# A change to a kernel

A Trainium2 kernel in raw Bass. Each change is traced through the code before it is run; then its result is given, and at the end why.

## The inputs

From the reference program:

~~~python
kernel_name = 'mk_recurrent_d1_jaxref_r8_5989d0'
_drawn_inputs = setup_inputs
def setup_inputs(seed: int=0):
    np.random.seed(seed)
    _w = jnp.asarray
    def _L0_attn_setup():
        import jax, jax.numpy as jnp
        import numpy as np
        import math
        B, S, DM = (1, 256, 512)
        H, HKV, HD = (32, 8, 128)
        EPS = 1e-06
        NEG_INF = -1e+30
        def _alibi_slopes(n_heads: int) -> np.ndarray:
            start = 2 ** (-2 ** (-(math.log2(n_heads) - 3)))
            return np.array([start * start ** i for i in range(n_heads)], dtype=np.float32)
        def _rmsnorm(t, w):
            tf = t.astype(jnp.float32)
            inv = jax.lax.rsqrt(jnp.mean(tf * tf, axis=-1, keepdims=True) + EPS)
            return (tf * inv * w).astype(t.dtype)
        key = jax.random.key(seed)
        ks = jax.random.split(key, 5)
        std = 0.02
        return {'x': jax.random.normal(ks[0], (B, S, DM), dtype=jnp.float32), 'Wq': jax.random.normal(ks[1], (H * HD, DM), dtype=jnp.float32) * std, 'Wk': jax.random.normal(ks[2], (HKV * HD, DM), dtype=jnp.float32) * std, 'Wv': jax.random.normal(ks[3], (HKV * HD, DM), dtype=jnp.float32) * std, 'Wo': jax.random.normal(ks[4], (H * HD, DM), dtype=jnp.float32).T * (std / math.sqrt(2 * 32)), 'q_norm_w': jnp.ones((HD,), dtype=jnp.float32), 'k_norm_w': jnp.ones((HD,), dtype=jnp.float32)}
    _L0_attn_in = _L0_attn_setup()
    def _L0_ffn_setup():
        import jax, jax.numpy as jnp
        import numpy as np
        ALPHA = 32
        R = 16
        SCALING = ALPHA / R
        key = jax.random.key(seed)
        k1, k2, k3, k4 = jax.random.split(key, 4)
        B_, S, D = (4, 256, 512)
        H, r, O = (8, R, 512)
        x = jax.random.normal(k1, (B_, S, D), dtype=jnp.float32)
        A = jax.random.normal(k2, (H, r, D), dtype=jnp.float32) * 0.02
        Bm = jax.random.normal(k3, (H, O, r), dtype=jnp.float32) * 0.02
        Wr = jax.random.normal(k4, (H, D), dtype=jnp.float32) * 0.02
        br = jnp.zeros((H,), dtype=jnp.float32)
        return {'x': x, 'A': A, 'B': Bm, 'Wr': Wr, 'br': br}
    _L0_ffn_in = _L0_ffn_setup()
    _d = {'L0_attn_x': _L0_attn_in['x'], 'L0_attn_Wq': _L0_attn_in['Wq'], 'L0_attn_Wk': _L0_attn_in['Wk'], 'L0_attn_Wv': _L0_attn_in['Wv'], 'L0_attn_Wo': _L0_attn_in['Wo'], 'L0_attn_q_norm_w': _L0_attn_in['q_norm_w'], 'L0_attn_k_norm_w': _L0_attn_in['k_norm_w'], 'L0_ffn_A': _L0_ffn_in['A'], 'L0_ffn_B': _L0_ffn_in['B'], 'L0_ffn_Wr': _L0_ffn_in['Wr'], 'L0_ffn_br': _L0_ffn_in['br']}
    _x0 = _d['L0_attn_x']
    _d['L0_attn_x'] = jax.random.normal(jax.random.fold_in(jax.random.key(seed), 1), (2, 512, 512), dtype=_x0.dtype)
    del _x0
    return _d
def setup_inputs(seed=0):
    import zlib
    import numpy as np
    out = dict(_drawn_inputs(seed))
    spreads = {'L0_attn_q_norm_w': (1.0, 0.6), 'L0_attn_k_norm_w': (1.0, 0.6), 'L0_ffn_br': (0.0, 0.8)}
    factors = {'L0_attn_Wq': 8.0,
     'L0_attn_Wk': 8.0,
     'L0_attn_Wv': 8.0,
     'L0_attn_Wo': 8.0,
     'L0_ffn_A': 8.0,
     'L0_ffn_B': 8.0,
     'L0_ffn_Wr': 8.0}
    for name, (base, spread) in spreads.items():
        noise = np.random.default_rng([zlib.crc32(name.encode()), seed]).standard_normal(out[name].shape)
        drawn = base * np.exp(spread * noise) if base else spread * noise
        out[name] = jnp.asarray(drawn.astype(out[name].dtype))
    for name, factor in factors.items():
        out[name] = (out[name] * factor).astype(out[name].dtype)
    return out
~~~

## The kernel

This version passes the check below. Parts that the changes do not touch are left out, as marked.

~~~python
from contextlib import ExitStack
import numpy as np
import concourse.bass as bass
from concourse import mybir
F32 = mybir.dt.float32
F32R = mybir.dt.float32r
ALU = mybir.AluOpType
ACT = mybir.ActivationFunctionType
AX = mybir.AxisListType
P = 128
BATCH, SEQ, DM = 2, 512, 512
HEADS, GROUPS, HD = 32, 8, 128
HPG = HEADS // GROUPS
QB = SEQ // P
BLOCKS = BATCH * QB
UNITS = GROUPS * BLOCKS
KC = DM // P
QW = HPG * HD
NORMED = HPG + 1
QK = NORMED * HD
QKV = QK + HD
EXPERTS, RANK = 8, 16
LOW = EXPERTS * RANK
AW = 256
FFN_SCALE = 2.0 * EXPERTS
# ... lines 26 to 31 stand in the diff
ADDS = {2: (0,), 5: (1,), 6: (2,), 7: (3, 4), 8: (6,), 9: (7,)}
ADDS_AT_END = {7: (5,)}
SILU_SLOT = 3
# ... lines 35 to 38 left out
C_END = C_FACTOR + GROUPS * NORMED
def constants():
# ... lines 41 to 43 left out
    c = np.zeros((P, C_END), np.float32)
# ... lines 45 to 48 left out
    f = np.ones((GROUPS, NORMED))
    f[:, :HPG] = -1.0 / (slopes.astype(np.float64).reshape(GROUPS, HPG) * math.sqrt(HD))
# ... lines 51 to 59 left out
PER_HEAD = counter([HPG] * BLOCKS)
# ... lines 61 to 65 left out
def build(nc, x, wqkv, wo, aw, bt, br, qkw, consts, y):
    with ExitStack() as ctx:
# ... lines 68 to 75 left out
        qkw_sb = sb("qkw_sb", [2])
        br_sb = sb("br_sb", [EXPERTS])
        x_sb = sb("x_sb", [BLOCKS, DM])
        xt_hi, xt_lo = (sb(f"xt_{p}", [KC, BLOCKS * P], F32R) for p in ("hi", "lo"))
        w_raw = sb("w_raw", [KC, QKV])
        w_hi, w_lo = (sb(f"w_{p}", [KC, QKV], F32R) for p in ("hi", "lo"))
        wo_raw = sb("wo_raw", [HPG, DM])
        wo_hi, wo_lo = (sb(f"wo_{p}", [HPG, DM], F32R) for p in ("hi", "lo"))
# ... lines 84 to 91 left out
        probs = sb("probs", [HPG, SEQ])
        pt_hi, pt_lo = (sb(f"pt_{p}", [QB, HPG * P], F32R) for p in ("hi", "lo"))
# ... lines 94 to 111 left out
        logit_max = sb("logit_max", [2])
        route = sb("route", [2, EXPERTS])
        route_sum = sb("route_sum", [2])
# ... lines 115 to 122 stand in the diff
        qkv_ps = psum("qkv_ps", [2, 512])
        score_ps = psum("score_ps", [2, 512])
        turn_ps = psum("turn_ps", [2, 512])
        mix_ps = psum("mix_ps", [512])
        mixed = mix_ps[:, :].rearrange("p (h n) -> p h n", h=HPG)
        out_ps = psum("out_ps", [512])
        qkv_flat = qkv_ps[:, :, :].rearrange("p a n -> p (a n)")
        v_ps = qkv_flat[:, QK:QKV]
# ... lines 131 to 138 stand in the diff
        ffn_loaded = sem("ffn_loaded")
        bt_loaded = sem("bt_loaded")
        w_first = [sem(f"w_first{c}") for c in range(KC)]
# ... lines 142 to 153 left out
        xt_lo_done = sem("xt_lo_done")
        aw_zeroed = sem("aw_zeroed")
# ... lines 156 to 164 left out
        lt_lo_done = sem("lt_lo_done")
# ... lines 166 to 186 left out
        qk_lo_ready = sem("qk_lo_ready")
        scores_ready = sem("scores_ready")
        scores_taken = sem("scores_taken")
        biased_ready = sem("biased_ready")
        exp_ready = sem("exp_ready")
        recip_ready = sem("recip_ready")
        probs_ready = sem("probs_ready")
# ... lines 194 to 209 left out
        def pipeline(eng, slot):
            with eng.Fori(0, GROUPS - 1) as g:
                for t in range(2, BLOCKS + 2):
                    slot(g, t, GROUPS)
            for t in range(2, BLOCKS + 2):
                slot(GROUPS - 1, t, 1)
# ... lines 216 to 225 left out
            return 0 <= t < BLOCKS * left
        block = ctx.enter_context(nc.Block())
        @block.sync
# ... lines 229 to 245 stand in the diff
            with sp.Fori(0, GROUPS - 1) as g:
                sp.wait_ge(w_lo_done, g * KC + KC)
                sp.dma_start(w_raw[:, :, :].rearrange("p c n -> p (c n)"), wqkv[bass.ds(g + 1, 1)].rearrange("a p n -> p (a n)")).then_inc(w_loaded, 16)
                sp.wait_ge(wo_lo_done, g * HPG + HPG)
                sp.dma_start(wo_raw[:, :, :].rearrange("p c n -> p (c n)"), wo[bass.ds(g + 1, 1)].rearrange("a p n -> p (a n)")).then_inc(wo_loaded, 16)
            for t in range(BLOCKS):
                if t < BLOCKS - 1:
                    sp.wait_ge(y_ready, t + 1)
                else:
                    sp.wait_ge(last_y_ready, 1)
                sp.dma_start(y[t * P:(t + 1) * P, :], acc[:, t, :]).then_inc(stored, 16)
            sp.wait_ge(stored, 16 * BLOCKS)
        @block.gpsimd
        def _(pool):
# ... lines 260 to 262 left out
            def inverse_std(t):
                pool.wait_ge(var_done, t + 1)
                nc.gpsimd.tensor_tensor(rstd[:, t:t + 1], var_eps[:, t:t + 1], minus_half[:, 0:1], ALU.pow).then_inc(rstd_done, 1)
            def split_w(group):
                for c in range(KC):
# ... lines 268 to 275 stand in the diff
            def inverse_rms(g, u):
                pool.wait_ge(mean_sq_ready, ONE(g, u, 1))
                nc.gpsimd.tensor_tensor(inv_rms[:, :], mean_sq[:, :], minus_half[:, 0:NORMED],
                                        ALU.pow).then_inc(inv_rms_ready, 1)
            def finish_y(m):
# ... lines 281 to 283 left out
                pool.wait_ge(acc_ready, 1 + ONE(GROUPS - 1, m, 1))
# ... lines 285 to 293 left out
            def slot(g, t, left):
# ... lines 295 to 298 left out
                if t % BLOCKS == 0 and here(t, left):
                    split_wo(g + t // BLOCKS)
# ... lines 301 to 304 left out
                        for m in ADDS.get(s, ()) + ADDS_AT_END.get(s, ()):
                            if t > SILU_SLOT and m < BLOCKS - 1:
                                finish_y(m)
# ... lines 308 to 324 stand in the diff
                    nc.scalar.activation(w_hi[:, c, :], w_raw[:, c, :], ACT.Copy).then_inc(w_hi_done, 1)
            def split_first_w(chunks):
# ... lines 327 to 335 stand in the diff
                nc.scalar.activation(xt_hi[:, :, t * P:(t + 1) * P],
                                     turn_ps[:, t % 2, :].rearrange("p (c n) -> p c n", c=KC),
                                     ACT.Copy).then_inc(xt_hi_done, 1)
            def route_exp(p):
                act.wait_ge(logits_done, 2 * p + 2)
                for b in range(2):
                    nc.scalar.activation(route[:, b, :], logits[:, b, :], ACT.Exp, bias=logit_max[:, b:b + 1], scale=-1.0,
                                         accum_out=route_sum[:, b:b + 1]).then_inc(route_done, 1)
            def turned_low_hi(p):
                act.wait_ge(low_turned, p + 1)
                nc.scalar.activation(lt_hi[:, p % 2, :, :], lt_ps[p], ACT.Copy).then_inc(lt_hi_done, 1)
            def keep_gate_in(t):
                act.wait_ge(gate_in_done, t + 1)
                nc.scalar.activation(gate[:, t, :], ffn_ps[t % 2][:, :], ACT.Copy, scale=FFN_SCALE).then_inc(gate_in_kept, 1)
            def gates():
                nc.scalar.activation(gate[:, :, :], gate[:, :, :], ACT.Silu).then_inc(gate_done, 1)
            def exponentials(g, t, heads):
                n = keys_of(t) * P
                for h in heads:
                    act.wait_ge(biased_ready, PER_HEAD(g, t, h + 1))
                    nc.scalar.activation(probs[:, h, 0:n], probs[:, h, 0:n], ACT.Exp, bias=neg_max[:, h:h + 1],
                                         scale=-1.0, accum_out=total[:, h:h + 1]).then_inc(exp_ready, 1)
# ... lines 358 to 360 left out
            def turned_qk_hi(g, u):
                t, b, ui = u - 1, u // QB % BATCH, u % QB
                q_ps, k_ps = turn_ps[:, turn_slot(t, 0), :], turn_ps[:, turn_slot(t, 1), 0:P]
                act.wait_ge(qk_turned, TWO(g, u, 1))
                nc.scalar.activation(q_hi[:, :] if ui > 0 else q_full[:, :], q_ps, ACT.Copy, scale=qkw_sb[:, 0:1]).then_inc(qk_hi_ready, 1)
                act.wait_ge(qk_turned, TWO(g, u, 2))
                if ui == 0:
                    nc.scalar.activation(k_full[:, :], k_ps, ACT.Copy, scale=qkw_sb[:, 1:2]).then_inc(k_full_ready, 1)
                nc.scalar.activation(k_hi[:, b, ui * P:(ui + 1) * P], k_ps, ACT.Copy, scale=qkw_sb[:, 1:2]).then_inc(qk_hi_ready, 1)
            def square_qk(g, u):
                act.wait_ge(qkv_ready, ONE(g, u, 1))
                nc.scalar.activation(squares[:, :, :].rearrange("p h d -> p (h d)"), qkv_flat[:, 0:QK],
                                     ACT.Square).then_inc(squares_ready, 1)
            def value_hi(g, u):
                nc.scalar.activation(v_hi[:, u // QB % BATCH, u % QB, :], v_ps, ACT.Copy).then_inc(v_hi_ready, 1)
            def turned_hi(g, t, j):
                act.wait_ge(probs_turned, PER_KEY_BLOCK(g, t, j + 1))
                nc.scalar.activation(pt_hi[:, j, :], turn_ps[:, turn_slot(t, 2 + j), :], ACT.Copy).then_inc(pt_hi_ready, 1)
            def slot(g, t, left):
                i = t % QB
                if here(t, left):
                    exponentials(g, t, range(0, 2))
                if here(t - 1, left):
                    mixed_hi(g, t - 1, left)
                if here(t, left):
                    exponentials(g, t, range(2, HPG))
                if here(t + 1, left):
                    turned_qk_hi(g, t + 1)
                split = held_back(t, left)
                if here(t + 2, left) and not split:
                    square_qk(g, t + 2)
                if here(t, left):
                    for j in range(min(2, i + 1)):
                        turned_hi(g, t, j)
                if here(t + 2, left):
                    if split:
                        square_qk(g, t + 2)
                        turned_hi(g, t, 2)
                    value_hi(g, t + 2)
                if here(t, left):
                    for j in range(3 if split else 2, i + 1):
                        turned_hi(g, t, j)
                if t % BLOCKS == BLOCKS - 3 and here(t + 3, left):
                    split_w(g + 1)
                if t % BLOCKS == 0 and here(t, left):
                    act.wait_ge(out_ready, ONE(g, t - 1, 1))
                    split_wo(g + t // BLOCKS)
                if left == 1 and t == SILU_SLOT:
                    gates()
            split_first_w(range(0, 1))
# ... lines 411 to 470 stand in the diff
                dve.wait_ge(bn_done, t + 1)
                nc.vector.bn_aggr(moments[:, t, :], bn[:, t, :]).then_inc(moments_done, 1)
                dve.wait_ge(moments_done, t + 1)
                nc.vector.tensor_scalar(var_eps[:, t:t + 1], moments[:, t, 1:2], LN_EPS, None, ALU.add).then_inc(var_done, 1)
            def normalize_x(t):
                dve.wait_ge(rstd_done, t + 1)
                nc.vector.tensor_scalar(x_sb[:, t, :], x_sb[:, t, :], moments[:, t, 0:1], rstd[:, t:t + 1],
                                        ALU.subtract, ALU.mult).then_inc(xn_done, 1)
            def split_first_w(c):
                dve.wait_ge(w_hi_done, c + 1)
                nc.vector.tensor_tensor(w_lo[:, c, :], w_raw[:, c, :], w_hi[:, c, :].bitcast(F32),
                                        ALU.subtract).then_inc(w_lo_done, 1)
            def turned_x_lo(t):
                dve.wait_ge(xt_hi_done, t + 1)
                nc.vector.tensor_tensor(xt_lo[:, :, t * P:(t + 1) * P],
                                        turn_ps[:, t % 2, :].rearrange("p (c n) -> p c n", c=KC),
                                        xt_hi[:, :, t * P:(t + 1) * P].bitcast(F32), ALU.subtract).then_inc(xt_lo_done, 1)
            def router_logits(p):
                dve.wait_ge(low_done, p + 1)
                for b in range(2):
                    nc.vector.tensor_tensor_reduce(logits[:, b, :], low_ps[p % 2][:, b, LOW:LOW + EXPERTS], br_sb[:, :],
                                                   -1.0, HUGE, ALU.add, ALU.min, logit_max[:, b:b + 1]).then_inc(logits_done, 1)
            def scale_low(p):
                dve.wait_ge(route_done, 2 * p + 2)
                nc.vector.reciprocal(route_inv[:, :], route_sum[:, :]).then_inc(route_inv_done, 1)
                dve.wait_ge(route_inv_done, p + 1)
                for b in range(2):
                    nc.vector.scalar_tensor_tensor(
                        out=low[:, p % 2, b, :].rearrange("p (e r) -> p e r", e=EXPERTS),
                        in0=low_ps[p % 2][:, b, 0:LOW].rearrange("p (e r) -> p e r", e=EXPERTS), scalar=route_inv[:, b:b + 1],
                        in1=route[:, b, :].unsqueeze(2).broadcast_to([P, EXPERTS, RANK]),
                        op0=ALU.mult, op1=ALU.mult).then_inc(low_scaled, 1)
            def turned_low_lo(p):
                dve.wait_ge(lt_hi_done, p + 1)
                nc.vector.tensor_tensor(lt_lo[:, p % 2, :, :], lt_ps[p], lt_hi[:, p % 2, :, :].bitcast(F32),
                                        ALU.subtract).then_inc(lt_lo_done, 1)
            def set_slope(g, t):
                if t > 0:
                    dve.wait_ge(biased_ready, PER_HEAD(g, t, 0))
# ... lines 510 to 517 left out
            def bias(g, t, h):
                n = keys_of(t) * P
                dve.wait_ge(scores_ready, PER_HEAD(g, t, h + 1))
                dve.sem_inc(scores_taken, 1)
                nc.vector.tensor_tensor_reduce(
                    probs[:, h, 0:n], score_ps[:, h % 2, 0:n], cst[:, C_DIST + SEQ - n:C_DIST + SEQ],
                    slope[:, h:h + 1], HUGE, ALU.add, ALU.min, neg_max[:, h:h + 1]).then_inc(biased_ready, 1)
            def normalize_probs(g, t):
                n = keys_of(t) * P
                for h in range(0, HPG, 2):
                    dve.wait_ge(exp_ready, PER_HEAD(g, t, h + 2))
                    nc.vector.reciprocal(recip[:, h:h + 2], total[:, h:h + 2]).then_inc(recip_ready, 1)
                    dve.wait_ge(recip_ready, TWO(g, t, h // 2 + 1))
                    for hh in (h, h + 1):
                        nc.vector.tensor_scalar(probs[:, hh, 0:n], probs[:, hh, 0:n], recip[:, hh:hh + 1], None,
                                                ALU.mult).then_inc(probs_ready, 1)
            def turned_qk_lo(g, u):
                t, b, ui = u - 1, u // QB % BATCH, u % QB
                ks = slice(ui * P, (ui + 1) * P)
                q_ps, k_ps = turn_ps[:, turn_slot(t, 0), :], turn_ps[:, turn_slot(t, 1), 0:P]
                if ui > 0:
                    dve.wait_ge(qk_hi_ready, TWO(g, u, 1))
                    nc.vector.scalar_tensor_tensor(out=q_lo[:, :], in0=q_ps, scalar=qkw_sb[:, 0:1], in1=q_hi[:, :].bitcast(F32),
                                                   op0=ALU.mult, op1=ALU.subtract).then_inc(qk_lo_ready, 1)
                dve.wait_ge(qk_hi_ready, TWO(g, u, 2))
                nc.vector.scalar_tensor_tensor(out=k_lo[:, b, ks], in0=k_ps, scalar=qkw_sb[:, 1:2], in1=k_hi[:, b, ks].bitcast(F32),
                                               op0=ALU.mult, op1=ALU.subtract).then_inc(qk_lo_ready, 1)
# ... lines 545 to 548 left out
            def mean_square(g, u):
                dve.wait_ge(squares_ready, ONE(g, u, 1))
                nc.vector.tensor_reduce(sums[:, :], squares[:, :, :], AX.X, ALU.add).then_inc(sums_ready, 1)
                dve.wait_ge(sums_ready, ONE(g, u, 1))
                nc.vector.tensor_scalar(mean_sq[:, :], sums[:, :], 1.0 / HD, RMS_EPS, ALU.mult, ALU.add).then_inc(mean_sq_ready, 1)
            def value_lo(g, u):
                b, ui = u // QB % BATCH, u % QB
                dve.wait_ge(v_hi_ready, ONE(g, u, 1))
                nc.vector.tensor_tensor(v_lo[:, b, ui, :], v_ps, v_hi[:, b, ui, :].bitcast(F32), ALU.subtract).then_inc(v_lo_ready, 1)
            def normalize_qk(g, u):
                dve.wait_ge(inv_rms_ready, ONE(g, u, 1))
                dve.wait_ge(factor_set, g + (u // BLOCKS + 1))
                nc.vector.tensor_tensor(inv[:, :], inv_rms[:, :], factor[:, :], ALU.mult).then_inc(inv_ready, 1)
                dve.wait_ge(inv_ready, ONE(g, u, 1))
                nc.vector.tensor_tensor(qk_norm[:, :, :], qkv_flat[:, 0:QK].rearrange("p (h d) -> p h d", h=NORMED),
                                        inv[:, :].unsqueeze(2).broadcast_to([P, NORMED, HD]), ALU.mult).then_inc(qk_norm_ready, 1)
            def turned_lo(g, t, j):
                dve.wait_ge(pt_hi_ready, PER_KEY_BLOCK(g, t, j + 1))
                nc.vector.tensor_tensor(pt_lo[:, j, :], turn_ps[:, turn_slot(t, 2 + j), :], pt_hi[:, j, :].bitcast(F32),
                                        ALU.subtract).then_inc(pt_lo_ready, 1)
# ... lines 569 to 578 left out
            def slot(g, t, left):
# ... lines 580 to 582 left out
                if here(t, left):
                    for h in range(HPG):
                        bias(g, t, h)
                    normalize_probs(g, t)
                if here(t + 1, left):
                    turned_qk_lo(g, t + 1)
# ... lines 589 to 593 left out
                if here(t + 2, left) and not split:
                    if (t + 2) % BLOCKS == 0:
                        set_factor(g, t + 2)
                    mean_square(g, t + 2)
                if here(t, left):
                    for j in range(min(2, i + 1)):
                        turned_lo(g, t, j)
                if here(t + 2, left):
                    if split:
                        mean_square(g, t + 2)
                        turned_lo(g, t, 2)
                    value_lo(g, t + 2)
                    if split and i == 3:
                        turned_lo(g, t, 3)
                    normalize_qk(g, t + 2)
                if here(t, left) and not split:
                    for j in range(2, i + 1):
                        turned_lo(g, t, j)
                if left == 1:
                    for m in ADDS_AT_END.get(t, ()):
                        add_out(g, m, left)
            moments_of(0)
# ... lines 616 to 693 stand in the diff
        def _(pe):
            def three(out, a_hi, a_lo, b_hi, b_lo, start, stop):
                pe.matmul(out, a_hi, b_hi, start=start, stop=False)
                pe.matmul(out, a_hi, b_lo, start=False, stop=False)
                return pe.matmul(out, a_lo, b_hi, start=False, stop=stop)
            def project(g, t, chunks=range(KC)):
                m = t % BLOCKS
                rows = slice(m * P, (m + 1) * P)
                if 0 in chunks:
# ... lines 703 to 705 left out
                    if t < 2:
                        pe.wait_ge(xt_lo_done, t + 1)
                for c in chunks:
                    if m == 0:
                        pe.wait_ge(w_lo_done, (g + t // BLOCKS) * KC + (c + 1))
                    for bank, lo, hi in ((0, 0, QW), (1, QW, QKV)):
                        last = three(qkv_ps[:, bank, 0:hi - lo], xt_hi[:, c, rows], xt_lo[:, c, rows],
                                     w_hi[:, c, lo:hi], w_lo[:, c, lo:hi], c == 0, c == KC - 1)
                if KC - 1 in chunks:
# ... lines 715 to 724 stand in the diff
                    tr = pe.transpose(turn_ps[:, t % 2, c * P:(c + 1) * P], x_sb[:, t, c * P:(c + 1) * P], ident)
                tr.then_inc(xt_turned, 1)
            def low_ranks(p):
# ... lines 728 to 731 left out
                pe.wait_ge(xt_lo_done, 2 * p + 2)
                for b in range(2):
                    rows = slice((2 * p + b) * P, (2 * p + b + 1) * P)
                    for c in range(KC):
                        last = three(low_ps[p % 2][:, b, :], xt_hi[:, c, rows], xt_lo[:, c, rows],
                                     aw_hi[:, c, :], aw_lo[:, c, :], c == 0, c == KC - 1)
# ... lines 738 to 745 stand in the diff
            def gate_in(t):
                if t == 0:
                    pe.wait_ge(ffn_lo_done, 2)
                pe.wait_ge(lt_lo_done, t // 2 + 1)
                if t % 4 >= 2:
                    pe.wait_ge(gate_in_kept, t - 1)
                a = t // 2 % 2
                three(ffn_ps[t % 2][:, :], lt_hi[:, a, t % 2, :], lt_lo[:, a, t % 2, :], bt_hi[:, :], bt_lo[:, :],
                      True, True).then_inc(gate_in_done, 1)
            def scores(g, t, h):
                n, hs, b = keys_of(t) * P, slice(h * HD, (h + 1) * HD), t // QB % BATCH
                if h == 0:
                    pe.wait_ge(qk_lo_ready, K_AND_Q_LO(g, t + 1, 0))
                    if t % QB == 0:
# ... lines 760 to 767 stand in the diff
                else:
                    last = three(out, q_hi[:, hs], q_lo[:, hs], k_hi[:, b, 0:n], k_lo[:, b, 0:n], True, True)
                last.then_inc(scores_ready, 1)
            def turn_q(g, u):
# ... lines 772 to 782 stand in the diff
                else:
                    pe.wait_ge(pt_lo_ready, PER_KEY_BLOCK(g, t, -1))
                for h in range(HPG):
                    tr = pe.transpose(turn_ps[:, turn_slot(t, 0), h * P:(h + 1) * P], qk_norm[:, h, :], ident)
                tr.then_inc(qk_turned, 1)
            def turn_k(g, u):
                t = u - 1
                if t > 0:
                    pe.wait_ge(pt_lo_ready, PER_KEY_BLOCK(g, t, 0))
                pe.transpose(turn_ps[:, turn_slot(t, 1), 0:P], qk_norm[:, HPG, :], ident).then_inc(qk_turned, 1)
            def turn_probs(g, t, j, left):
# ... lines 794 to 800 stand in the diff
                        pe.wait_ge(qk_lo_ready, K_AND_Q_LO(g, t + 2, j - 1))
                else:
                    pe.wait_ge(pt_lo_ready, PER_KEY_BLOCK(g, t, 0))
                if j == 0:
                    pe.wait_ge(probs_ready, PER_HEAD(g, t, HPG))
                for h in range(HPG):
                    tr = pe.transpose(turn_ps[:, turn_slot(t, 2 + j), h * P:(h + 1) * P], probs[:, h, j * P:(j + 1) * P], ident)
                tr.then_inc(probs_turned, 1)
            def mix(g, u, j):
# ... lines 810 to 817 left out
                last = three(mix_ps[:, :], v_hi[:, b, j, :], v_lo[:, b, j, :], pt_hi[:, j, :], pt_lo[:, j, :], j == 0, j == i)
                if j == i:
                    last.then_inc(mix_ready, 1)
            def out(g, u, heads, left):
                hi, lo = o_parts(u, left)
                bank = out_bank(u, left)
                if 0 in heads:
# ... lines 825 to 827 left out
                    elif left == 1 and u in (3, 4):
                        pe.wait_ge(qk_norm_ready, UNITS)
                        pe.wait_ge(v_lo_ready, UNITS)
                    elif left == 1 and u >= 5:
# ... lines 832 to 834 left out
                for h in heads:
                    if u % BLOCKS == 0:
                        pe.wait_ge(wo_lo_done, (g + u // BLOCKS) * HPG + (h + 1))
                    last = three(bank, hi[:, h, :], lo[:, h, :], wo_hi[:, h, :], wo_lo[:, h, :], h == 0, h == HPG - 1)
                if HPG - 1 in heads:
                    last.then_inc(out_ready, 1)
            def slot(g, t, left):
                i, before = t % QB, (t - 1) % QB
                if here(t, left):
                    scores(g, t, 0)
                    if before == QB - 1:
                        scores(g, t, 1)
                if here(t - 1, left):
                    if before == QB - 1:
                        mix(g, t - 1, before - 1)
                        if here(t + 1, left):
                            turn_q(g, t + 1)
                    mix(g, t - 1, before)
                if here(t, left) and before < QB - 1:
                    scores(g, t, 1)
                if here(t + 1, left) and before < QB - 1:
                    turn_q(g, t + 1)
                if here(t, left):
                    scores(g, t, 2)
                if here(t + 1, left):
                    turn_k(g, t + 1)
                if here(t, left):
                    scores(g, t, 3)
                due = t - 1 if left > 1 else OUT_LATE.get(t)
                if here(t + 2, left):
                    project(g, t + 2, range(KC - 1 if held_back(t, left) else KC))
                if left == 1 and t in OUT_EARLY:
                    out(g, OUT_EARLY[t], range(HPG), left)
                if here(t, left):
                    turn_probs(g, t, 0, left)
                    if i >= 1:
                        turn_probs(g, t, 1, left)
                if due is not None:
                    out(g, due, range(0, 3), left)
                elif held_back(t, left):
                    project(g, t + 2, range(KC - 1, KC))
                elif t == BLOCKS - 1:
                    out(g, OUT_LAST, range(0, 2), left)
                if here(t, left) and i >= 2:
                    turn_probs(g, t, 2, left)
                if due is not None:
                    out(g, due, range(3, HPG), left)
                if here(t, left):
                    for j in range(min(i, 2)):
                        mix(g, t, j)
                        if j == 0 and i >= 3:
                            turn_probs(g, t, 3, left)
# ... lines 887 to 939 stand in the diff
def kernel(L0_attn_x, L0_attn_Wq, L0_attn_Wk, L0_attn_Wv, L0_attn_Wo, L0_attn_q_norm_w, L0_attn_k_norm_w,
           L0_ffn_A, L0_ffn_B, L0_ffn_Wr, L0_ffn_br):
    import concourse.bacc as bacc
    from concourse.bass_utils import run_bass_kernel_spmd
    def by_group(w, heads):
        return np.asarray(w).reshape(GROUPS, heads * HD, KC, P).transpose(0, 3, 2, 1)
    wqkv = np.concatenate([by_group(L0_attn_Wq, HPG), by_group(L0_attn_Wk, 1), by_group(L0_attn_Wv, 1)], axis=3)
    wo = np.asarray(L0_attn_Wo).reshape(DM, GROUPS, HPG, HD).transpose(1, 3, 2, 0)
    aw = np.concatenate([np.asarray(L0_ffn_A).reshape(LOW, DM), np.asarray(L0_ffn_Wr)], axis=0)
    aw = aw.reshape(LOW + EXPERTS, KC, P).transpose(2, 1, 0)
    arrays = {
        "x": np.asarray(L0_attn_x).reshape(BLOCKS * P, DM),
        "wqkv": wqkv.reshape(GROUPS, P, KC * QKV),
        "wo": wo.reshape(GROUPS, P, HPG * DM),
        "aw": aw.reshape(P, KC * (LOW + EXPERTS)),
        "bt": np.asarray(L0_ffn_B).transpose(0, 2, 1).reshape(LOW, DM),
        "br": np.broadcast_to(np.asarray(L0_ffn_br), (P, EXPERTS)),
        "qkw": np.stack([np.asarray(L0_attn_q_norm_w), np.asarray(L0_attn_k_norm_w)], axis=1),
# ... lines 958 to 966 left out
~~~

## The check

Each version is built for the chip and then run in the instruction-level simulator with its race detector on. The run must end, and the outputs must be finite and agree with the reference within bounds. A version can fail by a data race, a semaphore race, a deadlock, NaN or inf, wrong values, a read of memory that it has not written, or a refusal by the build. The simulator fills memory that was never written with NaN and refuses most reads of bytes that still belong to an earlier tile.

## Change 1, to the kernel above

~~~diff
--- before.py
+++ after.py
@@ -26,6 +26,7 @@
 LN_EPS, RMS_EPS = 1e-5, 1e-6
 MASKED = 1e30
 HUGE = 3e38
+WARMING = 9
 OUT_EARLY = {4: 1, 6: 3, 7: 5}
 OUT_LATE = {5: 2, 6: 4}
 OUT_LAST = 6
@@ -115,8 +116,8 @@
         route_inv = sb("route_inv", [2])
         low = probs[:, 0:2, 2 * P:4 * P].rearrange("p a (s l) -> p a s l", s=2)
         aw_raw = sb("aw_raw", [KC, LOW + EXPERTS])
-        aw_hi = pt_hi[:, 0:2, :].rearrange("p a (b n) -> p (a b) n", b=2)
-        aw_lo = pt_lo[:, 0:2, :].rearrange("p a (b n) -> p (a b) n", b=2)
+        aw_hi = wo_hi[:, 2:HPG, :].rearrange("p a (b n) -> p (a b) n", b=2)
+        aw_lo = wo_lo[:, 2:HPG, :].rearrange("p a (b n) -> p (a b) n", b=2)
         lt_hi = pt_hi[:, 2, :].rearrange("p (a s n) -> p a s n", a=2, s=2)
         lt_lo = pt_lo[:, 2, :].rearrange("p (a s n) -> p a s n", a=2, s=2)
         bt_raw = gate[:, BLOCKS - 1, :]
@@ -131,8 +132,7 @@
         last_out_ps = {3: qkv_ps[:, 0, :], 4: qkv_ps[:, 1, :], 6: qkv_ps[:, 0, :], 7: qkv_ps[:, 1, :]}
         ffn_ps = [mix_ps, out_ps]
         low_ps = [b[:, :].rearrange("p (s n) -> p s n", s=2) for b in ffn_ps]
-        lt_ps = [t.rearrange("p (s n) -> p s n", s=2) for t in
-                 (score_ps[:, 0, 0:2 * P], score_ps[:, 1, 0:2 * P], turn_ps[:, 0, 0:2 * P], turn_ps[:, 1, 0:2 * P])]
+        lt_ps = [score_ps[:, b, 0:2 * P].rearrange("p (s n) -> p s n", s=2) for b in (0, 0, 0, 1)]
         x_loaded = [sem(f"x_loaded{t}") for t in range(BLOCKS)]
         ident_loaded = sem("ident_loaded")
         small_loaded = sem("small_loaded")
@@ -229,17 +229,24 @@
         def _(sp):
             def load_x(t):
                 sp.dma_start(x_sb[:, t, :], x[t * P:(t + 1) * P, :]).then_inc(x_loaded[t], 16)
+            def load_w(c):
+                sp.dma_start(w_raw[:, c, :], wqkv[0:1, :, c * QKV:(c + 1) * QKV].rearrange("a p n -> p (a n)")).then_inc(w_first[c], 16)
             load_x(0)
+            load_w(0)
             sp.dma_start(ident, consts[:, C_IDENT:C_DIST]).then_inc(ident_loaded, 16)
-            for c in range(KC):
-                sp.dma_start(w_raw[:, c, :], wqkv[0:1, :, c * QKV:(c + 1) * QKV].rearrange("a p n -> p (a n)")).then_inc(w_first[c], 16)
             load_x(1)
+            for c in range(1, KC):
+                load_w(c)
             load_x(2)
             sp.dma_start(aw_raw[:, :, :].rearrange("p c n -> p (c n)"), aw).then_inc(ffn_loaded, 16)
             sp.dma_start(cst[:, C_DIST:C_END], consts[:, C_DIST:C_END]).then_inc(small_loaded, 16)
-            for t in range(3, BLOCKS):
+            sp.dma_start(br_sb[:, :], br).then_inc(small_loaded, 16)
+            sp.dma_start(qkw_sb[:, :], qkw).then_inc(small_loaded, 16)
+            for t in range(3, 6):
                 load_x(t)
             sp.dma_start(bt_raw, bt).then_inc(bt_loaded, 16)
+            for t in range(6, BLOCKS):
+                load_x(t)
             sp.dma_start(wo_raw[:, :, :].rearrange("p c n -> p (c n)"), wo[0:1].rearrange("a p n -> p (a n)")).then_inc(wo_loaded, 16)
             sp.wait_ge(xt_turned, BLOCKS)
             sp.dma_start(x_sb[:, :, :], x.rearrange("(t p) n -> p t n", p=P)).then_inc(x_again, 16)
@@ -268,8 +275,8 @@
                     pool.wait_ge(w_hi_done, group * KC + (c + 1))
                     nc.gpsimd.tensor_tensor(w_lo[:, c, :], w_raw[:, c, :], w_hi[:, c, :].bitcast(F32),
                                             ALU.subtract).then_inc(w_lo_done, 1)
-            def split_wo(group):
-                for h in range(HPG):
+            def split_wo(group, heads=range(HPG)):
+                for h in heads:
                     pool.wait_ge(wo_hi_done, group * HPG + (h + 1))
                     nc.gpsimd.tensor_tensor(wo_lo[:, h, :], wo_raw[:, h, :], wo_hi[:, h, :].bitcast(F32),
                                             ALU.subtract).then_inc(wo_lo_done, 1)
@@ -308,17 +315,18 @@
             for t in range(3):
                 inverse_std(t)
             inverse_rms(0, 0)
-            for t in range(3, BLOCKS):
+            for t in range(3, 6):
                 inverse_std(t)
             inverse_rms(0, 1)
-            split_wo(0)
+            for t in range(6, BLOCKS):
+                inverse_std(t)
+            split_wo(0, range(0, 2))
             inverse_rms(0, 2)
             inverse_rms(0, 3)
+            split_wo(0, range(2, HPG))
             pipeline(pool, slot)
         @block.scalar
         def _(act):
-            act.dma_start(qkw_sb[:, :], qkw).then_inc(small_loaded, 16)
-            act.dma_start(br_sb[:, :], br).then_inc(small_loaded, 16)
             def split_w(group):
                 act.wait_ge(w_loaded, group * 16)
                 for c in range(KC):
@@ -327,9 +335,9 @@
                 for c in chunks:
                     act.wait_ge(w_first[c], 16)
                     nc.scalar.activation(w_hi[:, c, :], w_raw[:, c, :], ACT.Copy).then_inc(w_hi_done, 1)
-            def split_wo(group):
+            def split_wo(group, heads=range(HPG)):
                 act.wait_ge(wo_loaded, group * 16 + 16)
-                for h in range(HPG):
+                for h in heads:
                     nc.scalar.activation(wo_hi[:, h, :], wo_raw[:, h, :], ACT.Copy).then_inc(wo_hi_done, 1)
             def turned_x_hi(t):
                 act.wait_ge(xt_turned, t + 1)
@@ -411,60 +419,60 @@
             turned_x_hi(0)
             split_first_w(range(1, KC))
             act.wait_ge(ffn_loaded, 16)
-            act.wait_ge(aw_zeroed, 1)
+            act.wait_ge(aw_zeroed, 2)
             nc.scalar.activation(aw_hi[:, :, 0:LOW + EXPERTS], aw_raw[:, :, :], ACT.Copy).then_inc(ffn_hi_done, 1)
             square_qk(0, 0)
             value_hi(0, 0)
             turned_x_hi(1)
+            route_exp(0)
             turned_x_hi(2)
             turned_x_hi(3)
-            route_exp(0)
-            turned_x_hi(4)
             act.wait_ge(bt_loaded, 16)
             nc.scalar.activation(bt_hi[:, :], bt_raw, ACT.Copy).then_inc(ffn_hi_done, 1)
+            square_qk(0, 1)
+            value_hi(0, 1)
+            act.wait_ge(small_loaded, 48)
+            turned_qk_hi(0, 0)
+            turned_x_hi(4)
             turned_x_hi(5)
             turned_low_hi(0)
-            act.wait_ge(small_loaded, 48)
-            turned_qk_hi(0, 0)
             route_exp(1)
-            square_qk(0, 1)
-            turned_low_hi(1)
-            value_hi(0, 1)
+            exponentials(0, 0, range(0, 2))
             keep_gate_in(0)
-            keep_gate_in(1)
-            exponentials(0, 0, range(0, 2))
-            turned_x_hi(6)
-            exponentials(0, 0, range(2, 3))
-            keep_gate_in(2)
-            exponentials(0, 0, range(3, HPG))
-            turned_x_hi(7)
-            keep_gate_in(3)
-            split_wo(0)
-            route_exp(2)
+            exponentials(0, 0, range(2, HPG))
             turned_qk_hi(0, 1)
-            route_exp(3)
+            split_wo(0, range(0, 2))
             square_qk(0, 2)
             value_hi(0, 2)
+            turned_low_hi(1)
+            keep_gate_in(1)
+            turned_x_hi(6)
+            turned_x_hi(7)
+            keep_gate_in(2)
+            exponentials(0, 1, range(0, 2))
+            keep_gate_in(3)
+            route_exp(2)
+            exponentials(0, 1, range(2, HPG))
+            turned_hi(0, 0, 0)
+            turned_qk_hi(0, 2)
+            square_qk(0, 3)
+            value_hi(0, 3)
+            route_exp(3)
+            for j in range(2):
+                turned_hi(0, 1, j)
             turned_low_hi(2)
-            turned_low_hi(3)
-            turned_hi(0, 0, 0)
-            exponentials(0, 1, range(0, 2))
+            split_wo(0, range(2, HPG))
             keep_gate_in(4)
             keep_gate_in(5)
-            exponentials(0, 1, range(2, HPG))
+            turned_low_hi(3)
             keep_gate_in(6)
             keep_gate_in(7)
             mixed_hi(0, 0, GROUPS)
-            turned_qk_hi(0, 2)
-            square_qk(0, 3)
-            for j in range(2):
-                turned_hi(0, 1, j)
-            value_hi(0, 3)
             pipeline(act, slot)
         @block.vector
         def _(dve):
-            nc.vector.memset(pt_hi[:, 0:2, :].bitcast(F32), 0.0)
-            nc.vector.memset(pt_lo[:, 0:2, :].bitcast(F32), 0.0).then_inc(aw_zeroed, 1)
+            nc.vector.memset(aw_hi.bitcast(F32), 0.0).then_inc(aw_zeroed, 1)
+            nc.vector.memset(aw_lo.bitcast(F32), 0.0).then_inc(aw_zeroed, 1)
             def moments_of(t):
                 dve.wait_ge(x_loaded[t], 16)
                 nc.vector.bn_stats(bn[:, t, :], x_sb[:, t, :]).then_inc(bn_done, 1)
@@ -616,78 +624,79 @@
             normalize_x(0)
             split_first_w(0)
             turned_x_lo(0)
-            for c in range(1, KC):
-                split_first_w(c)
+            split_first_w(1)
+            split_first_w(2)
             moments_of(1)
-            moments_of(2)
+            split_first_w(3)
             normalize_x(1)
-            normalize_x(2)
             dve.wait_ge(ffn_hi_done, 1)
             nc.vector.tensor_tensor(aw_lo[:, :, 0:LOW + EXPERTS], aw_raw[:, :, :], aw_hi[:, :, 0:LOW + EXPERTS].bitcast(F32),
                                     ALU.subtract).then_inc(ffn_lo_done, 1)
+            moments_of(2)
             turned_x_lo(1)
             mean_square(0, 0)
+            normalize_x(2)
             moments_of(3)
-            moments_of(4)
-            turned_x_lo(2)
             value_lo(0, 0)
-            normalize_x(3)
             dve.wait_ge(small_loaded, 48)
             set_factor(0, 0)
             set_slope(0, 0)
             normalize_qk(0, 0)
-            normalize_x(4)
+            router_logits(0)
+            normalize_x(3)
+            scale_low(0)
+            turned_x_lo(2)
+            moments_of(4)
+            moments_of(5)
             turned_x_lo(3)
-            router_logits(0)
-            turned_x_lo(4)
-            scale_low(0)
-            moments_of(5)
-            moments_of(6)
-            normalize_x(5)
-            normalize_x(6)
             dve.wait_ge(ffn_hi_done, 2)
             nc.vector.tensor_tensor(bt_lo[:, :], bt_raw, bt_hi[:, :].bitcast(F32), ALU.subtract).then_inc(ffn_lo_done, 1)
+            normalize_x(4)
+            normalize_x(5)
+            mean_square(0, 1)
+            value_lo(0, 1)
+            turned_qk_lo(0, 0)
+            turned_x_lo(4)
+            normalize_qk(0, 1)
             turned_x_lo(5)
+            turned_low_lo(0)
+            router_logits(1)
+            bias(0, 0, 0)
+            bias(0, 0, 1)
+            scale_low(1)
+            bias(0, 0, 2)
+            bias(0, 0, 3)
+            moments_of(6)
             moments_of(7)
+            turned_qk_lo(0, 1)
+            normalize_x(6)
             normalize_x(7)
-            turned_low_lo(0)
-            turned_qk_lo(0, 0)
-            router_logits(1)
-            scale_low(1)
-            mean_square(0, 1)
+            normalize_probs(0, 0)
+            mean_square(0, 2)
             turned_low_lo(1)
-            bias(0, 0, 0)
-            value_lo(0, 1)
-            bias(0, 0, 1)
-            normalize_qk(0, 1)
-            bias(0, 0, 2)
+            value_lo(0, 2)
             turned_x_lo(6)
-            bias(0, 0, 3)
+            normalize_qk(0, 2)
             turned_x_lo(7)
-            normalize_probs(0, 0)
+            bias(0, 1, 0)
+            bias(0, 1, 1)
             router_logits(2)
+            bias(0, 1, 2)
+            bias(0, 1, 3)
             scale_low(2)
-            turned_qk_lo(0, 1)
+            turned_lo(0, 0, 0)
+            normalize_probs(0, 1)
+            turned_qk_lo(0, 2)
+            mean_square(0, 3)
+            value_lo(0, 3)
             router_logits(3)
+            normalize_qk(0, 3)
             scale_low(3)
-            mean_square(0, 2)
-            value_lo(0, 2)
+            for j in range(2):
+                turned_lo(0, 1, j)
             turned_low_lo(2)
             turned_low_lo(3)
-            bias(0, 1, 0)
-            bias(0, 1, 1)
-            normalize_qk(0, 2)
-            turned_lo(0, 0, 0)
-            bias(0, 1, 2)
-            bias(0, 1, 3)
-            normalize_probs(0, 1)
             mixed_lo(0, 0, GROUPS)
-            turned_qk_lo(0, 2)
-            mean_square(0, 3)
-            for j in range(2):
-                turned_lo(0, 1, j)
-            value_lo(0, 3)
-            normalize_qk(0, 3)
             dve.wait_ge(acc_ready, 1)
             pipeline(dve, slot)
         @block.tensor
@@ -715,10 +724,12 @@
                     last.then_inc(qkv_ready, 1)
             def turn_x(t):
                 pe.wait_ge(xn_done, t + 1)
-                if t == 6:
+                if t == 4:
                     pe.wait_ge(qk_hi_ready, 1)
-                elif t == 7:
+                elif t == 5:
                     pe.wait_ge(qk_lo_ready, 1)
+                elif t >= 6:
+                    pe.wait_ge(qk_lo_ready, t - 4)
                 elif t >= 2:
                     pe.wait_ge(xt_lo_done, t - 1)
                 for c in range(KC):
@@ -738,8 +749,10 @@
                 last.then_inc(low_done, 1)
             def turn_low(p):
                 pe.wait_ge(low_scaled, 2 * p + 2)
-                if p >= 2:
-                    pe.wait_ge(qk_lo_ready, p)
+                if p == 1:
+                    pe.wait_ge(biased_ready, PER_HEAD(0, 0, 3))
+                elif p >= 2:
+                    pe.wait_ge(biased_ready, PER_HEAD(0, 1, p + 1))
                 for b in range(2):
                     tr = pe.transpose(lt_ps[p][:, b, :], low[:, p % 2, b, :], ident)
                 tr.then_inc(low_turned, 1)
@@ -760,8 +773,8 @@
                         pe.wait_ge(k_full_ready, PER_BATCH(g, t, 1))
                 if t > 0 or h >= 2:
                     pe.wait_ge(biased_ready, PER_HEAD(g, t, h - 1))
-                else:
-                    pe.wait_ge(lt_lo_done, h + 1)
+                if t < 2 and h == 0:
+                    pe.wait_ge(lt_lo_done, t + 1)
                 out = score_ps[:, h % 2, 0:n]
                 if t % QB == 0:
                     last = pe.matmul(out, q_full[:, hs], k_full[:, :], start=True, stop=True)
@@ -772,11 +785,11 @@
                 pe.wait_ge(qk_norm_ready, ONE(g, u, 1))
                 t = u - 1
                 if u == 0:
+                    pe.wait_ge(xt_lo_done, 4)
+                elif u == 1:
                     pe.wait_ge(xt_lo_done, 6)
-                elif u == 1:
+                elif u == 2:
                     pe.wait_ge(xt_lo_done, BLOCKS)
-                elif u == 2:
-                    pe.wait_ge(lt_lo_done, BLOCKS // 2)
                 elif (t - 1) % QB == 0:
                     pe.wait_ge(qk_lo_ready, K_AND_Q_LO(g, u, 0))
                     pe.wait_ge(pt_lo_ready, PER_KEY_BLOCK(g, t, 0))
@@ -794,7 +807,7 @@
                 if j >= 2:
                     pe.wait_ge(pt_lo_ready, PER_KEY_BLOCK(g, t, j - 1))
                 elif t == 0:
-                    pe.wait_ge(lt_lo_done, BLOCKS // 2 - 1)
+                    pe.wait_ge(xt_lo_done, BLOCKS - 1)
                 elif here(t + 1, left):
                     pe.wait_ge(qk_hi_ready, TWO(g, t + 1, j + 1))
                     if j == 1 or (t + 1) % QB > 0:
@@ -887,53 +900,58 @@
                 if t == BLOCKS and left == 1:
                     out(g, OUT_LAST, range(2, HPG), left)
                     out(g, BLOCKS - 1, range(HPG), left)
+            pe.wait_ge(aw_zeroed, 1)
+            zeros = aw_hi.rearrange("p c n -> p (c n)")[:, 0:512]
+            for _ in range(WARMING):
+                pe.matmul(score_ps[:, 0, :], zeros[:, 0:P], zeros, start=True, stop=True)
             pe.wait_ge(ident_loaded, 16)
             turn_x(0)
             project(0, 0)
             turn_x(1)
+            low_ranks(0)
             turn_x(2)
-            low_ranks(0)
+            project(0, 1, range(0, 2))
             turn_x(3)
+            project(0, 1, range(2, KC))
+            turn_q(0, 0)
+            turn_k(0, 0)
             turn_x(4)
-            low_ranks(1)
             turn_x(5)
             turn_low(0)
-            turn_q(0, 0)
-            turn_k(0, 0)
-            project(0, 1)
+            low_ranks(1)
+            scores(0, 0, 0)
+            scores(0, 0, 1)
+            gate_in(0)
+            scores(0, 0, 2)
+            scores(0, 0, 3)
+            turn_q(0, 1)
+            turn_k(0, 1)
+            project(0, 2)
             turn_low(1)
-            scores(0, 0, 0)
-            gate_in(0)
             gate_in(1)
-            scores(0, 0, 1)
             turn_x(6)
-            scores(0, 0, 2)
+            turn_x(7)
             gate_in(2)
-            scores(0, 0, 3)
-            turn_x(7)
+            scores(0, 1, 0)
+            scores(0, 1, 1)
             gate_in(3)
             low_ranks(2)
-            turn_q(0, 1)
-            turn_k(0, 1)
+            scores(0, 1, 2)
+            scores(0, 1, 3)
+            turn_probs(0, 0, 0, GROUPS)
+            turn_q(0, 2)
+            turn_k(0, 2)
+            project(0, 3)
             low_ranks(3)
-            project(0, 2)
+            turn_probs(0, 1, 0, GROUPS)
+            turn_probs(0, 1, 1, GROUPS)
             turn_low(2)
-            turn_low(3)
-            turn_probs(0, 0, 0, GROUPS)
-            scores(0, 1, 0)
-            scores(0, 1, 1)
             gate_in(4)
             gate_in(5)
-            scores(0, 1, 2)
-            scores(0, 1, 3)
+            turn_low(3)
             gate_in(6)
             gate_in(7)
             mix(0, 0, 0)
-            turn_q(0, 2)
-            turn_k(0, 2)
-            project(0, 3)
-            turn_probs(0, 1, 0, GROUPS)
-            turn_probs(0, 1, 1, GROUPS)
             out(0, 0, range(HPG), GROUPS)
             mix(0, 1, 0)
             pipeline(pe, slot)
~~~

### Trace

1. Hunks, in order.
 - `WARMING = 9` is added.
 - `aw_hi`/`aw_lo` move from `pt_*[:, 0:2]` to `wo_*[:, 2:HPG]`.
 - `lt_ps` moves from score and turn banks to score banks 0,0,0,1.
 - SP reorders its loads and takes over `br` and `qkw` from the ACT queue.
 - Pool and ACT `split_wo` take `heads`, and the first call is split 0:2 and 2:4.
 - The Pool prologue interleaves `inverse_std` and `inverse_rms` differently.
 - The ACT prologue is reordered, and `aw_zeroed` is awaited at 2.
 - DVE memsets give two increments, and its prologue is reordered.
 - `turn_x`, `turn_low`, `scores`, `turn_q`, `turn_probs` change their waits.
 - PE gains warming matmuls, and its prologue is reordered.

2. Warming. `zeros` is the first 512 columns of `aw_hi`, 2 x 512 F32R per partition, so the shape fits. The first memset gives `aw_zeroed` 1 before PE reads. The later ACT write of `aw_hi` stands after `turned_x_hi(0)`, which waits for `xt_turned` 1. That comes from `turn_x(0)`, issued behind the warming matmuls; the Trainium skill's TensorE page says matmuls complete in program order. The output is score bank 0, 512 fp32, one bank, whose next writer is also PE.

3. `aw` in `wo`. Can ACT `split_wo(0, range(2, HPG))` write `wo_hi[:, 2:4]` while `low_ranks(3)` still reads? It follows `route_exp(3)`, which waits for `logits_done` 8, and DVE's `router_logits(3)` waits for `low_done` 4. Pool's `wo_lo` write waits for `wo_hi_done` 3 and 4. Ordered.

4. Loads. `small_loaded` still reaches 48 from three DMAs, all awaited in full. `br_sb` is first read by `router_logits(0)`, behind `dve.wait_ge(small_loaded, 48)`. `qkw_sb` is first read by `turned_qk_hi(0, 0)`, behind the same wait on ACT. Each x tile keeps its own semaphore.

5. Turn banks, which old waits show as q0 in 0, k0 in 1, q1 in 0, k1 in 1, p(0,0) in 0, q2 in 1.
 - `turn_q(0,0)` waits for `xt_lo_done` 4, so x2 and x3 are consumed.
 - `turn_x(4)` waits for `qk_hi_ready` 1, and `turn_x(5)` for `qk_lo_ready` 1.
 - `turn_q(0,1)` waits for 6; `turn_x(6)` and `(7)` wait for `qk_lo_ready` 2 and 3, which are q_lo and k_lo of u=1.
 - `turn_probs(0,0,0)` waits for `xt_lo_done` 7, and `turn_q(0,2)` for 8.
 These banks are handed over properly.

6. Score banks. `scores(0,0,0)` waits for `lt_lo_done` 1. `turn_low(1)` waits for `biased_ready` 3, so head 2 has left bank 0. `scores(0,1,0)` waits for `lt_lo_done` 2. `turn_low(2)` waits for 7 and `turn_low(3)` for 8, matching heads 2 and 3 of t=1. `scores(0,2,·)` has no new wait, but `gate_in(4)` and `gate_in(6)` already made PE wait for `lt_lo_done` 3 and 4.

7. FFN banks. `gate_in(5)` now precedes `turn_low(3)`. Does it overwrite `out_ps` while `scale_low(3)` reads it? It waits for `lt_lo_done` 3, from `turned_low_lo(2)`, which stands after `scale_low(3)` on DVE's FIFO. Covered. `lt_hi` slot 0 is rewritten by `turned_low_hi(2)` only after `keep_gate_in(1)`, and slot 1 by `turned_low_hi(3)` after `keep_gate_in(3)`. The first waits of `low_ranks` are left out.

8. `probs`. It is a single buffer `[HPG, SEQ]`. Who still needs t=0's values when t=1 writes? `bias(0,1,h)` writes `probs[:, h, 0:256]`, and its only wait is `scores_ready`, PER_HEAD(0,1,h+1) = 5 to 8. `turn_probs(0,0,0)` reads `probs[:, h, 0:128]` for all four heads. The old PE list had `turn_probs(0, 0, 0, GROUPS)` before `scores(0, 1, 0)`, so each `scores_ready` implied that the transposes had finished. The new list has `scores(0,1,0)` through `scores(0,1,3)`, then `turn_probs(0,0,0)`. That protection has gone.

9. Follow it with numbers. `scores(0,1,3)` waits for `biased_ready` PER_HEAD(0,1,2) = 6, so the writes of heads 0 and 1 have already replaced t=0's probabilities. It increments `scores_ready` to 8. DVE may then run `bias(0,1,3)`, writing `probs[:, 3, 0:256]`. PE goes straight on to the transposes, whose printed waits are `xt_lo_done` 7 and `probs_ready` 4. Both are met by DVE work before `bias(0,1,0)`: `turned_x_lo(6)` and `normalize_probs(0, 0)`. Nothing makes PE wait for `biased_ready` 8 or for an `exp_ready` of t=1, and nothing makes `bias(0,1,3)` wait for `probs_turned`.

10. ACT is in the same position. `exponentials(0, 1, range(2, HPG))` rewrites heads 2 and 3 in place after `biased_ready` 7 and 8, and ACT's `turned_hi(0,0,0)`, the first wait on `probs_turned`, stands after it. So PE reads `probs[:, 3, 0:128]` with a DVE write and an ACT write to the same bytes unordered against it. This holds on every schedule, since no semaphore path exists.

11. `pt_hi[:, 0]` has a second fault. ACT runs `turned_hi(0,1,0)` before `mixed_hi(0,0)`, and PE runs `turn_probs(0,1,0)` before `mix(0,0,0)`. `gate_in(4)` waits for `lt_lo_done` 3, which follows `turned_hi(0,1,·)` on ACT and `turned_lo(0,1,·)` on DVE. So `mix(0,0,0)` reads block 0 of t=1 in place of t=0. That path is ordered, so by itself it would give finite wrong values for the first query block in group 0.

12. Deadlock. DVE's `scale_low(2)` needs `route_exp(2)`, placed on ACT ahead of `exponentials(0,1,range(2, HPG))`. DVE's `turned_lo(0,0,0)` needs ACT past `exponentials(0,1,·)`, whose biases DVE has already issued. Pool's `inverse_rms(0,2)` stands behind `split_wo(0, 0:2)`, which ACT reaches after `turned_qk_hi(0,1)`. No cycle appears in the printed lines.

13. Weighing. The unordered accesses to `probs` are met first, at `turn_probs(0,0,0)` against `bias(0,1,2..3)` and the exponentials, and exist on every schedule. The stale or overwritten probabilities would also spoil the values, but only at the final comparison. The forecast is that the race detector reports a data race on `probs`.

Verdict before the run: it fails with a data race (chance of passing: 3 in 100).

### Result

The version failed with a data race.

~~~text
RaceCondition: Single-core race (core 0)
READ(probs) without proper synchronization with prior op WRITE(probs) which is Activation instruction #41, but this READ is only synchronized with Activation instructions through #40.
Prior Instruction I-347 : ACT Activation wait:S[biased_ready]>=5 out=[dt.float32@probs_set:[[2048, 128], [1, 256]], dt.float32@total_set:[[4, 128], [1, 1]]] in=[dt.float32@probs_set:[[2048, 128], [1, 256]], dt.float32@neg_max_set:[[4, 128], [1, 1]], -1, 0] func=ActivationFunctionType.Exp  update:S[exp_ready]++1
Current Instruction I-2253 :  PE Matmult wait:S[probs_ready]>=4 out=[dt.float32@turn_ps_set:[[1024, 128], [1, 128]]] in=[dt.float32@cst_set:[[712, 128], [1, 128]], dt.float32@probs_set:[[2048, 128], [1, 128]]] start_tensor_calc=True stop_tensor_calc=True is_transpose=True tile_size=(128, 128) tile_position=(0, 0) 
~~~

## Trying a fix

Steps 8 to 10 found it: I-2253 is `turn_probs(0, 0, 0)` (`probs_ready` 4); I-347, ACT #41, is head 0's t=1 exponential (`biased_ready` 5, 256 columns), beyond PE's #40. Transposes must precede `scores(0, 1, 0)`. For step 11's `pt_hi`/`pt_lo` overwrite, `mix(0, 0, 0)` goes before t=1 transposes.

~~~diff
--- before.py
+++ after.py
@@ -459,6 +459,4 @@
             value_hi(0, 3)
             route_exp(3)
-            for j in range(2):
-                turned_hi(0, 1, j)
             turned_low_hi(2)
             split_wo(0, range(2, HPG))
@@ -469,4 +467,6 @@
             keep_gate_in(7)
             mixed_hi(0, 0, GROUPS)
+            for j in range(2):
+                turned_hi(0, 1, j)
             pipeline(act, slot)
         @block.vector
@@ -693,9 +693,9 @@
             normalize_qk(0, 3)
             scale_low(3)
-            for j in range(2):
-                turned_lo(0, 1, j)
             turned_low_lo(2)
             turned_low_lo(3)
             mixed_lo(0, 0, GROUPS)
+            for j in range(2):
+                turned_lo(0, 1, j)
             dve.wait_ge(acc_ready, 1)
             pipeline(dve, slot)
@@ -933,4 +933,5 @@
             turn_x(7)
             gate_in(2)
+            turn_probs(0, 0, 0, GROUPS)
             scores(0, 1, 0)
             scores(0, 1, 1)
@@ -939,11 +940,8 @@
             scores(0, 1, 2)
             scores(0, 1, 3)
-            turn_probs(0, 0, 0, GROUPS)
             turn_q(0, 2)
             turn_k(0, 2)
             project(0, 3)
             low_ranks(3)
-            turn_probs(0, 1, 0, GROUPS)
-            turn_probs(0, 1, 1, GROUPS)
             turn_low(2)
             gate_in(4)
@@ -953,4 +951,6 @@
             gate_in(7)
             mix(0, 0, 0)
+            turn_probs(0, 1, 0, GROUPS)
+            turn_probs(0, 1, 1, GROUPS)
             out(0, 0, range(HPG), GROUPS)
             mix(0, 1, 0)
~~~

Each t=1 `scores_ready` now follows the t=0 transposes, so bias and exponentials cannot overtake them. `probs_turned` 2 and 3 follow `mix(0, 0, 0)`, which protects both `pt` halves. The early transposes need only `probs_ready` 4 and `xt_lo_done` 7, both supplied by work PE has already fed, and `turn_k(0, 2)` waits for their consumption. No cycle appears; the left-out waits of `low_ranks`, `mix` and `out` remain the risk. Chance of passing: 82 in 100.

The patched version passed the check.

The run confirms that the patched order passes the check; the patched version was not run on a chip. The patch cures the fault and gives up issuing t=1's scores before t=0's transposes, and t=1's transposes before the last FFN work. "Transposes must precede `scores(0, 1, 0)`" is too strong: between `scores(0, 1, 1)` and `scores(0, 1, 2)` would do, had `bias(0, 1, 0)` a wait for `probs_turned` 1. The hunks for `pt_hi` and `pt_lo` were not tested alone.

## Why change 1 failed

The deciding rule, from the Trainium skill's overview and the message: engines run in parallel, and only a semaphore path orders them. The first kernel transposed before `scores(0, 1, 0)`. In-order PE completion (Trainium skill, TensorE page) then carried the order through `scores_ready` and `biased_ready` to ACT.

A chip would be harmed. By the code, heads 0 and 1 are overwritten before the transpose on every schedule, whatever ACT does (not run).

The trace in hindsight. The forecast of a data race on `probs` was right. Steps 8 to 10 decided it. Step 10 names only "heads 2 and 3" for ACT, and step 13 lists `bias(0,1,2..3)` first; the message reports ACT's head 0, which the same missing order covers.

Step 11's second fault was not run alone. The patched version lacks it: `turn_probs(0, 1, 0, GROUPS)` follows `mix(0, 0, 0)`, and the `turned_hi(0, 1, j)` and `turned_lo(0, 1, j)` loops follow in turn.

Step 5 inferred the turn banks, since `turn_slot` is left out; step 7 set aside the unseen waits of `low_ranks`. The patched run passed with both, but tested neither by itself.

To carry over. When an engine's instruction list is reordered around an in-place buffer, check that the last read of the old unit is still issued before the instruction whose semaphore releases the next unit's writes, both being compute instructions of that engine, or that those writes wait for a semaphore that the last read's completion raises. Do the same for each staging buffer filled from it.
